# A change to a kernel

A Trainium2 kernel in Tile for eight cores. Each change is traced through the code before it is run; then its result is given, and at the end why.

## The inputs

From the reference program:

~~~python
kernel_name = 'mk_rec_standalone_d1_rec_r8_aebe8f'
_drawn_inputs = setup_float32
def setup_float32(seed: int=0):
    np.random.seed(seed)
    _w = jnp.asarray
    def _rec_inputs():
        import jax
        import jax.numpy as jnp
        _rk = jax.random.key(0)
        r_w_features = jax.random.uniform(jax.random.fold_in(_rk, 1), (1024, 5120), jnp.float32, 0.0, 1)
        r_b_features = jax.random.uniform(jax.random.fold_in(_rk, 2), (1024, 5120), jnp.float32, 0.0, 1)
        r_white_to_move = jax.random.uniform(jax.random.fold_in(_rk, 3), (1024, 1), jnp.float32, 0.0, 0.999707)
        return (r_w_features, r_b_features, r_white_to_move)
    r_w_features, r_b_features, r_white_to_move = _rec_inputs()
    def _L0_rec_setup():
        import jax, jax.numpy as jnp
        import numpy as np
        INPUT_LAYER_SIZE = 5120
        L1, L2, L3 = (256, 32, 32)
        key = jax.random.key(0)
        ks = jax.random.split(key, 12)
        B = 512
        w_features = jax.random.uniform(ks[0], (B, INPUT_LAYER_SIZE), dtype=jnp.float32)
        b_features = jax.random.uniform(ks[1], (B, INPUT_LAYER_SIZE), dtype=jnp.float32)
        white_to_move = jax.random.uniform(ks[2], (B, 1), dtype=jnp.float32)
        s_in = 1.0 / np.sqrt(INPUT_LAYER_SIZE)
        s1 = 1.0 / np.sqrt(2 * L1)
        s2 = 1.0 / np.sqrt(L2)
        s3 = 1.0 / np.sqrt(L3)
        W_in = jax.random.uniform(ks[3], (L1, INPUT_LAYER_SIZE), jnp.float32, -s_in, s_in)
        b_in = jax.random.uniform(ks[4], (L1,), jnp.float32, -s_in, s_in)
        W1 = jax.random.uniform(ks[5], (L2, 2 * L1), jnp.float32, -s1, s1)
        b1 = jax.random.uniform(ks[6], (L2,), jnp.float32, -s1, s1)
        W2 = jax.random.uniform(ks[7], (L3, L2), jnp.float32, -s2, s2)
        b2 = jax.random.uniform(ks[8], (L3,), jnp.float32, -s2, s2)
        W3 = jax.random.uniform(ks[9], (1, L3), jnp.float32, -s3, s3)
        b3 = jax.random.uniform(ks[10], (1,), jnp.float32, -s3, s3)
        return {'w_features': w_features, 'b_features': b_features, 'white_to_move': white_to_move, 'W_in': W_in, 'b_in': b_in, 'W1': W1, 'b1': b1, 'W2': W2, 'b2': b2, 'W3': W3, 'b3': b3}
    _L0_rec_all = _L0_rec_setup()
    _L0_rec_in = {k: v for k, v in _L0_rec_all.items() if k in ('W_in', 'b_in', 'W1', 'b1', 'W2', 'b2', 'W3', 'b3')}
    del _L0_rec_all
    return {'r_w_features': r_w_features, 'r_b_features': r_b_features, 'r_white_to_move': r_white_to_move, 'L0_rec_W_in': _L0_rec_in['W_in'], 'L0_rec_b_in': _L0_rec_in['b_in'], 'L0_rec_W1': _L0_rec_in['W1'], 'L0_rec_b1': _L0_rec_in['b1'], 'L0_rec_W2': _L0_rec_in['W2'], 'L0_rec_b2': _L0_rec_in['b2'], 'L0_rec_W3': _L0_rec_in['W3'], 'L0_rec_b3': _L0_rec_in['b3']}
def setup_float32(seed=0):
    import zlib
    import numpy as np
    out = dict(_drawn_inputs(seed))
    spreads = {}
    factors = {}
    for name, (base, spread) in spreads.items():
        noise = np.random.default_rng([zlib.crc32(name.encode()), seed]).standard_normal(out[name].shape)
        drawn = base * np.exp(spread * noise) if base else spread * noise
        out[name] = jnp.asarray(drawn.astype(out[name].dtype))
    for name, factor in factors.items():
        out[name] = (out[name] * factor).astype(out[name].dtype)
    return out
def setup_inputs():
    return {k: jnp.asarray(v).astype(jnp.bfloat16) for k, v in setup_float32(0).items()}
~~~

## The kernel

This version passes the check below.

~~~python
import concourse.bass as bass
import concourse.tile as tile
from concourse import mybir
from concourse.libnrt import (
    PhysicalAddress,
    get_dma_mask_from_physical,
    logical_to_physical_core_id,
)
from concourse.masks import make_identity
BF = mybir.dt.bfloat16
F32 = mybir.dt.float32
ALU = mybir.AluOpType
AF = mybir.ActivationFunctionType
POOL = mybir.EngineType.Pool
KG = ("core_b", "hbm")
PE = mybir.EngineType.PE
def input_shard_spec():
    return {
        "r_w_features": ("core_a", KG),
        "r_b_features": ("core_a", KG),
        "L0_rec_W_in": (None, KG),
    }
def _peer(arm, rank):
    first = arm.logical - arm.logical % 8
    return logical_to_physical_core_id(first + rank, arm.node_id_4 & 1, trn_type="TRN2")
def _pick(mask, taken, n):
    got = [e for e in range(16) if (mask >> e) & 1 and not (taken >> e) & 1][:n]
    assert len(got) == n
    return sum(1 << e for e in got)
def kernel(tc, ins, outs):
    nc = tc.nc
    feats = (ins["r_w_features"], ins["r_b_features"])
    W = ins["L0_rec_W_in"]
    t = ins["r_white_to_move"]
    out = outs[0]
    NB = 5
    NC = 8
    GROUPS = ((0, 1, 2), (3, 4), (5, 6))
    NG = len(GROUPS)
    QR = 16
    GR = [QR * len(cs) for cs in GROUPS]
    with (
        tc.sbuf_pool(name="sb", bufs=1) as sb,
        tc.psum_pool(name="acc", bufs=3) as acc,
        tc.psum_pool(name="ps", bufs=1) as ps,
        tc.manual_schedule(),
    ):
        def load(dst, src):
            nc.sync.dma_start(out=dst, in_=src.rearrange("r (a k) -> a r k", a=4))
        WN = [sb.tile([128, 1280], BF, name=f"WN{h}") for h in range(2)]
        FN = [[sb.tile([128, 640], BF, name=f"FN{c}_{x}") for x in range(2)] for c in range(NC)]
        WT = [sb.tile([128, NB, 128], F32, name=f"WT{h}") for h in range(2)]
        FT = [sb.tile([128, NB, 128], F32, name=f"FT{c}") for c in range(NC)]
        def load_w(h):
            load(WN[h][:], W[128 * h : 128 * h + 128])
        def load_f(c):
            for x in range(2):
                load(FN[c][x][:], feats[x][64 * c : 64 * c + 64])
        load_w(0)
        load_f(0)
        load_w(1)
        for c in (1, 2, 3, 4, 7, 5, 6):
            load_f(c)
        zer = sb.tile([128, 512], BF, name="zer")
        nc.vector.memset(zer[:], 0.0)
        ones = sb.tile([1, 256], BF, name="ones")
        nc.vector.memset(ones[:], 1.0)
        dump = sb.tile([1, 256], BF, name="dump")
        nc.scalar.activation(out=dump[:], in_=ones[:], func=AF.Copy)
        def warm(n):
            wps = acc.tile([128, 2, 128], F32, name="pa")
            for i in range(n):
                nc.tensor.matmul(wps[:], zer[:, 0:128], zer[:, 0:256], start=True, stop=True)
        warm(20)
        rvL = [sb.tile([128, 8, 128], BF, name=f"rvL{i}") for i in range(2)]
        fin = sb.tile([1, 1024], BF, name="fin")
        h2 = [sb.tile([33, 128], BF, name=f"h2{i}") for i in range(3)]
        h3 = [sb.tile([33, 128], BF, name=f"h3{i}") for i in range(3)]
        for i in range(2):
            nc.scalar.activation(out=rvL[i][:], in_=zer[:].unsqueeze(1).to_broadcast([128, 2, 512]), func=AF.Copy)
        nc.scalar.activation(out=fin[:], in_=zer[0:1].unsqueeze(1).to_broadcast([1, 2, 512]), func=AF.Copy)
        for i in range(3):
            nc.vector.memset(h2[i][:], 1.0)
            nc.vector.memset(h3[i][:], 1.0)
        ident = sb.tile([128, 128], BF, name="ident")
        make_identity(nc, ident[:])
        nident = sb.tile([128, 128], BF, name="nident")
        nc.scalar.activation(out=nident[:], in_=ident[:], func=AF.Copy, scale=-1.0)
        hident = sb.tile([128, 128], BF, name="hident")
        nc.scalar.activation(out=hident[:], in_=ident[:], func=AF.Copy, scale=0.5)
        g = nc.gpsimd
        bin_ = sb.tile([128, 2], BF, name="bin")
        with nc.allow_non_contiguous_dma(reason="256 biases"):
            g.dma_start(out=bin_[:], in_=ins["L0_rec_b_in"][:].rearrange("(h p) -> p h", h=2))
        b4 = sb.tile([128, 2], F32, name="b4")
        pid = g.partition_id()
        half = (pid // 4) * 512
        tN = sb.tile([128, 2], BF, name="tN")
        tNf = sb.tile([128, 2], F32, name="tNf")
        with nc.allow_non_contiguous_dma(reason="64 rows"):
            g.dma_start(
                out=tN[:],
                in_=t[bass.ds(half + 448, 64), :].rearrange("(i u) o -> o i u", u=2).to_broadcast([4, 32, 2]),
            )
        tO = sb.tile([128, 112], BF, name="tO")
        tO2 = sb.tile([128, 32], F32, name="tO2")
        tq = t[bass.ds(half + (pid % 4) * 16, 7 * 64), :].rearrange("(c r) o -> o c r", r=64)
        g.dma_start(out=tO[:].rearrange("p (c i) -> p c i", i=16), in_=tq[:, :, 0:16].to_broadcast([128, 7, 16]))
        brow = sb.tile([1, 256], BF, name="brow")
        g.dma_start(out=brow[:], in_=ins["L0_rec_b_in"][:].unsqueeze(0))
        b1row = sb.tile([1, 32], BF, name="b1row")
        g.dma_start(out=b1row[:], in_=ins["L0_rec_b1"][:].unsqueeze(0))
        W1N = sb.tile([32, 512], BF, name="W1N")
        g.dma_start(out=W1N[:], in_=ins["L0_rec_W1"][:, :])
        W1T = sb.tile([128, 4, 32], BF, name="W1T")
        W2N = sb.tile([32, 32], BF, name="W2N")
        g.dma_start(out=W2N[:], in_=ins["L0_rec_W2"][:, :])
        W2T = sb.tile([33, 32], BF, name="W2T")
        g.dma_start(out=W2T[32:33, :], in_=ins["L0_rec_b2"][:].unsqueeze(0))
        W3T = sb.tile([33, 1], BF, name="W3T")
        with nc.allow_non_contiguous_dma(reason="32 weights"):
            g.dma_start(out=W3T[0:32, :], in_=ins["L0_rec_W3"][:, :].rearrange("o k -> k o"))
        g.dma_start(out=W3T[32:33, :], in_=ins["L0_rec_b3"][:].unsqueeze(0))
        rv = [sb.tile([128, 4, 4 * n], BF, name=f"rv{i}") for i, n in enumerate(GR)]
        def tr_rows(dst, src, n=2):
            nc.vector.transpose(
                out=dst.rearrange("p b (i u) -> p u b i", u=n),
                in_=src.bitcast(F32).rearrange("p (u b j) -> p u b j", u=n, b=NB),
            )
        def tr_w(h):
            tr_rows(WT[h][:], WN[h][:], 4)
        def tr_f(c):
            for x in range(2):
                tr_rows(FT[c][:, :, 64 * x : 64 * x + 64], FN[c][x][:])
        def bf_view(tile_):
            v = tile_[:].rearrange("p b r -> p (b r)").bitcast(BF)
            return v.rearrange("p (b r e) -> p b e r", b=NB, e=2)
        with tc.collective(
            replica_groups=[list(range(8))],
            shared_outs=[v[:] for v in rv] + [v[:] for v in rvL] + [fin[:]],
            sems=NG + 4,
        ) as cc:
            pa = {}
            def mm(c, h):
                if c not in pa:
                    pa[c] = acc.tile([128, 2, 128], F32, name="pa")
                wv, fv = bf_view(WT[h]), bf_view(FT[min(c, 7)])
                n = 128 if c < 7 else 64
                for k in range(2 * NB):
                    b, e = divmod(k, 2)
                    f = fv[:, b, e]
                    if c >= 7:
                        f = f.rearrange("p (x r) -> p x r", x=2)[:, :, 32 * (c - 7) : 32 * (c - 6)]
                    nc.tensor.matmul(pa[c][:, h, 0:n], wv[:, b, e], f, start=(k == 0), stop=(k == 2 * NB - 1))
            def engines(arm, r, dst, n, taken=0):
                return _pick(get_dma_mask_from_physical(_peer(arm, r), _peer(arm, dst)), taken, n)
            def to(arm, dst, mask, src, ap, sem):
                ph = PhysicalAddress.from_phys(_peer(arm, dst))
                return bass.RemoteDMATransfer(
                    dma_engine_mask=mask, srcs=[src], dsts=[bass.Dst(ap, rid=arm.pa.rid, pnc=ph.pnc, write_sem=sem.sem)]
                )
            def send_group(gi, Eg):
                for arm in tc.SwitchCoreId([POOL], n=512):
                    r = arm.logical % 8
                    A, me = divmod(r, 4)
                    taken, tr = 0, []
                    for d in range(4):
                        m = engines(arm, r, 4 * A + d, 4, taken)
                        taken |= m
                        tr.append(to(arm, 4 * A + d, m, Eg[:, d].rearrange("p h x i -> p (h x i)"), rv[gi][:, me], cc.sems[gi]))
                    cc.remote_dma_fused(tr)
            def got_group(gi):
                cc.wait_inc(cc.sems[gi], 16, acquire=[rv[gi][:]])
            ARRIVALS = ((NG, 64), (NG + 1, 64), (NG + 2, 40), (NG + 3, 16))
            def self_signals():
                for arm in tc.SwitchCoreId([POOL], n=512):
                    r = arm.logical % 8
                    if r:
                        me = PhysicalAddress.from_phys(_peer(arm, r)).pnc
                        for i, n in ARRIVALS:
                            while n > 0:
                                k = min(n, 16)
                                cc.remote_sem_update(cc.sems[i], pid=me, routing_id=arm.pa.rid, dma_engine_mask=engines(arm, r, r, k))
                                n -= k
            def send_last(i):
                sem = cc.sems[NG + i]
                for arm in tc.SwitchCoreId([POOL], n=512):
                    r = arm.logical % 8
                    m = engines(arm, r, 0, 8)
                    tr = [to(arm, 0, m, EL[i][:], rvL[i][:, r], sem)]
                    cc.remote_dma_fused(tr)
            def got_last(i):
                cc.wait_inc(cc.sems[NG + i], 64, acquire=[rvL[i][:]])
            def send_y(i, y, chunks):
                n = len(chunks)
                sem = cc.sems[NG + 2 + i]
                for arm in tc.SwitchCoreId([POOL], n=512):
                    r = arm.logical % 8
                    A, me = divmod(r, 4)
                    taken, tr = 0, []
                    for j, c in enumerate(chunks):
                        m = engines(arm, r, 0, 1, taken)
                        taken |= m
                        row = 512 * A + 64 * c + QR * me
                        tr.append(to(arm, 0, m, y[:, QR * j : QR * j + QR], fin[:, row : row + QR], sem))
                    cc.remote_dma_fused(tr)
            def got_y(i, chunks):
                cc.wait_inc(cc.sems[NG + 2 + i], 8 * len(chunks), acquire=[fin[:]])
            E = [sb.tile([128, 4, 2, 2, n], BF, name=f"E{i}") for i, n in enumerate(GR)]
            EL = [sb.tile([128, 128], BF, name=f"EL{i}") for i in range(2)]
            def evac(c, h):
                v = pa[c][:, h]
                gi = [i for i, cs in enumerate(GROUPS) if c in cs][0]
                at = QR * GROUPS[gi].index(c)
                nc.scalar.activation(
                    out=E[gi][:, :, h, :, at : at + QR].rearrange("p q x i -> p x q i"),
                    in_=v.rearrange("p (x q i) -> p x q i", x=2, q=4),
                    func=AF.Identity,
                    bias=b4[:, h : h + 1],
                )
            NR = [GR[0] + GR[1], GR[2], 128]
            S0 = sb.tile([128, 4, NR[0]], F32, name="S0")
            S1 = ps.tile([128, 2, 2, NR[1]], F32, name="S1")
            S2 = ps.tile([128, 4, 2, 2, 32], F32, name="S2")
            s2 = [sb.tile([128, 2, 4 * GR[i]], F32, name=f"s2{i}") for i in range(2)]
            H1 = {2: sb.tile([128, 4, 2, 2, 32], BF, name="h12")}
            Y = [sb.tile([1, NR[i]], BF, name=f"y{i}") for i in range(3)]
            def reduce0(i):
                o = sum(GR[:i])
                eng = (nc.gpsimd, nc.vector)[i]
                eng.tensor_tensor(s2[i][:], rv[i][:, 0:2], rv[i][:, 2:4], ALU.add)
                s2v = s2[i][:].rearrange("p s (x i) -> p s x i", x=4)
                eng.tensor_tensor(S0[:, :, o : o + GR[i]], s2v[:, 0], s2v[:, 1], ALU.add)
            def reduce1():
                for j, wts in enumerate(((ident, nident), (hident, hident))):
                    for x in range(2):
                        for s in range(4):
                            v = rv[2][:, s].rearrange("p (h x i) -> p h x i", h=2, x=2)[:, :, x]
                            nc.tensor.matmul(S1[:, j], wts[x][:], v, start=(x == 0 and s == 0), stop=(x == 1 and s == 3))
            def reduce2(i):
                for A in range(2):
                    for h in range(2):
                        nc.tensor.matmul(
                            S2[:, 2 * h : 2 * h + 2, A, i],
                            brow[:, 128 * h : 128 * h + 128],
                            ones[:, 0:64].rearrange("p (x i) -> p x i", x=2),
                            start=(h == 0),
                            stop=False,
                        )
                    for s in range(4):
                        nc.tensor.matmul(
                            S2[:, :, A, i],
                            ident[:],
                            rvL[i][:, 4 * A + s].rearrange("p (x i) -> p x i", x=4),
                            start=False,
                            stop=(s == 3),
                        )
                nc.vector.tensor_scalar(H1[2][:, :, :, i], S2[:, :, :, i], 0.0, 1.0, ALU.max, ALU.min)
            def mix(i):
                n = NR[i]
                u = sb.tile([128, 2, n], F32, name=f"u{i}")
                a = sb.tile([128, 4, n], BF, name=f"a{i}")
                H1[i] = sb.tile([128, 4, n], BF, name=f"h1{i}")
                if i == 0:
                    Sv = S0[:].rearrange("p (h c) r -> p h c r", c=2)
                    d = sb.tile([128, 2, n], F32, name="d0")
                    nc.vector.tensor_tensor(d[:], Sv[:, :, 0], Sv[:, :, 1], ALU.subtract)
                    nc.vector.tensor_tensor(u[:], d[:], tO[:, 0:n].unsqueeze(1).to_broadcast([128, 2, n]), ALU.mult)
                    nc.vector.tensor_tensor(a[:, 0:2], Sv[:, :, 1], u[:], ALU.add)
                    nc.vector.tensor_tensor(a[:, 2:4], Sv[:, :, 0], u[:], ALU.subtract)
                else:
                    nc.vector.tensor_tensor(u[:], S1[:, 0], tO2[:].unsqueeze(1).to_broadcast([128, 2, n]), ALU.mult)
                    nc.vector.tensor_tensor(a[:, 0:2], S1[:, 1], u[:], ALU.add)
                    nc.vector.tensor_tensor(a[:, 2:4], S1[:, 1], u[:], ALU.subtract)
                nc.vector.tensor_scalar(H1[i][:], a[:], 0.0, 1.0, ALU.max, ALU.min)
            def l1(i):
                n = NR[i]
                p1 = PL[i][0][:, 0:n]
                nc.tensor.matmul(p1, b1row[:], ones[:, 0:n], start=True, stop=False)
                for m in range(4):
                    k = 2 * (m % 2) + m // 2 if i == 2 else m
                    v = H1[i][:, k].rearrange("p a i r -> p (a i r)") if i == 2 else H1[i][:, k]
                    nc.tensor.matmul(p1, W1T[:, m], v, start=False, stop=(m == 3))
                nc.vector.tensor_scalar(h2[i][0:32, 0:n], p1, 0.0, 1.0, ALU.max, ALU.min)
            def l2(i):
                n = NR[i]
                p2 = PL[i][1][:, 0:n]
                nc.tensor.matmul(p2, W2T[:], h2[i][:, 0:n], start=True, stop=True)
                nc.vector.tensor_scalar(h3[i][0:32, 0:n], p2, 0.0, 1.0, ALU.max, ALU.min)
            def l3(i):
                n = NR[i]
                p3 = PL[i][2][0:1, 0:n]
                nc.tensor.matmul(p3, W3T[:], h3[i][:, 0:n], start=True, stop=True)
                nc.vector.tensor_copy(Y[i][:], p3)
            d7 = sb.tile([128, 640], BF, name="d7")
            p7 = sb.tile([128, 640], BF, name="p7")
            X7 = [sb.tile([128, 640], BF, name=f"X7{x}") for x in range(2)]
            PLL = [ps.tile([32, 3, 128], F32, name=f"PL{i}") for i in range(3)]
            PL = [[p[:, j] for j in range(3)] for p in PLL]
            nc.scalar.activation(out=b4[:], in_=bin_[:], func=AF.Copy, scale=0.25)
            nc.scalar.activation(out=tNf[:], in_=tN[:], func=AF.Copy)
            def chunk(c):
                for h in range(2):
                    mm(c, h)
                if c >= 7:
                    nc.scalar.activation(out=EL[c - 7][:].rearrange("p (h r) -> p h r", h=2), in_=pa[c][:, :, 0:64], func=AF.Copy)
                    return
                for h in range(2):
                    evac(c, h)
            self_signals()
            tr_w(0)
            tr_f(0)
            tr_w(1)
            chunk(0)
            for c in (1, 2):
                tr_f(c)
                chunk(c)
            send_group(0, E[0])
            for c in (3, 4):
                tr_f(c)
                chunk(c)
            send_group(1, E[1])
            got_group(0)
            nc.vector.tensor_tensor(d7[:], FN[7][0][:], FN[7][1][:], ALU.subtract)
            for u in range(2):
                k = slice(320 * u, 320 * u + 320)
                nc.scalar.activation(out=p7[:, k], in_=d7[:, k], func=AF.Copy, scale=tNf[:, u : u + 1])
            tr_f(5)
            nc.vector.tensor_tensor(X7[0][:], FN[7][1][:], p7[:], ALU.add)
            nc.vector.tensor_tensor(X7[1][:], FN[7][0][:], p7[:], ALU.subtract)
            tr_f(6)
            for x in range(2):
                tr_rows(FT[7][:, :, 64 * x : 64 * x + 64], X7[x][:])
            nc.vector.tensor_scalar(tO2[:], tO[:, 80:112], 0.5, None, ALU.subtract)
            reduce0(0)
            chunk(5)
            chunk(6)
            send_group(2, E[2])
            chunk(7)
            send_last(0)
            chunk(8)
            send_last(1)
            got_group(1)
            reduce0(1)
            for a in range(4):
                nc.vector.transpose(out=W1T[32 * a : 32 * a + 32], in_=W1N[:].rearrange("o (m a j) -> o a m j", m=4, a=4)[:, a])
            nc.vector.transpose(out=W2T[0:32, :], in_=W2N[:])
            got_group(2)
            got_last(0)
            got_last(1)
            mix(0)
            warm(8)
            reduce1()
            l1(0)
            reduce2(0)
            l2(0)
            mix(1)
            l1(1)
            reduce2(1)
            l3(0)
            l2(1)
            l1(2)
            send_y(0, Y[0], GROUPS[0] + GROUPS[1])
            l3(1)
            l2(2)
            send_y(1, Y[1], GROUPS[2])
            got_y(0, GROUPS[0] + GROUPS[1])
            got_y(1, GROUPS[2])
            l3(2)
            o3 = out[:, :].rearrange("(a r) o -> o a r", a=2)
            nc.sync.dma_start(out=o3[:, :, 448:512], in_=Y[2][:].rearrange("p (a r) -> p a r", a=2))
        nc.scalar.dma_start(out=o3[:, :, 0:448], in_=fin[:].rearrange("p (a r) -> p a r", a=2)[:, :, 0:448])
~~~

## The check

Each version is built for the chip and then run in the instruction-level simulator with its race detector on. The run must end, and the outputs must be finite and agree with the reference within bounds. A version can fail by a data race, a semaphore race, a deadlock, NaN or inf, wrong values, a read of memory that it has not written, or a refusal by the build. The simulator fills memory that was never written with NaN and refuses most reads of bytes that still belong to an earlier tile. Tile gives a tile its slot at its first write; tiles of one tag take their slots in the order in which the code first writes them, while other ready work may be reordered; a deadlock over slots is found when the kernel is built.

## Change 1, to the kernel above

~~~diff
--- before.py
+++ after.py
@@ -82,6 +82,8 @@
         for i in range(3):
             nc.vector.memset(h2[i][:], 1.0)
             nc.vector.memset(h3[i][:], 1.0)
+        nil = sb.tile([128, 32], BF, name="nil")
+        nc.vector.memset(nil[:], 0.0)
         ident = sb.tile([128, 128], BF, name="ident")
         make_identity(nc, ident[:])
         nident = sb.tile([128, 128], BF, name="nident")
@@ -137,7 +139,7 @@
             return v.rearrange("p (b r e) -> p b e r", b=NB, e=2)
         with tc.collective(
             replica_groups=[list(range(8))],
-            shared_outs=[v[:] for v in rv] + [v[:] for v in rvL] + [fin[:]],
+            shared_outs=[v[:] for v in rv] + [v[:] for v in rvL] + [fin[:], nil[:]],
             sems=NG + 4,
         ) as cc:
             pa = {}
@@ -171,17 +173,19 @@
                     cc.remote_dma_fused(tr)
             def got_group(gi):
                 cc.wait_inc(cc.sems[gi], 16, acquire=[rv[gi][:]])
-            ARRIVALS = ((NG, 64), (NG + 1, 64), (NG + 2, 40), (NG + 3, 16))
             def self_signals():
+                la, lb, y0, y1 = cc.sems[NG : NG + 4]
                 for arm in tc.SwitchCoreId([POOL], n=512):
                     r = arm.logical % 8
                     if r:
                         me = PhysicalAddress.from_phys(_peer(arm, r)).pnc
-                        for i, n in ARRIVALS:
-                            while n > 0:
-                                k = min(n, 16)
-                                cc.remote_sem_update(cc.sems[i], pid=me, routing_id=arm.pa.rid, dma_engine_mask=engines(arm, r, r, k))
-                                n -= k
+                        for n, sems in ((16, (la, lb, y0, y1)), (16, (la, lb, y0)), (8, (la, lb, y0)), (8, (la, lb)), (16, (la, lb))):
+                            m = engines(arm, r, r, n)
+                            tell = [bass.Dst(rid=arm.pa.rid, pnc=me, write_sem=s.sem) for s in sems]
+                            first = bass.Dst(nil[:, 16:32], rid=arm.pa.rid, pnc=me, write_sem=sems[0].sem)
+                            cc.remote_dma_fused(
+                                [bass.RemoteDMATransfer(dma_engine_mask=m, srcs=[nil[:, 0:16]], dsts=[first], tell=tell[1:])]
+                            )
             def send_last(i):
                 sem = cc.sems[NG + i]
                 for arm in tc.SwitchCoreId([POOL], n=512):
@@ -316,15 +320,16 @@
                 tr_f(c)
                 chunk(c)
             send_group(0, E[0])
-            for c in (3, 4):
-                tr_f(c)
-                chunk(c)
-            send_group(1, E[1])
-            got_group(0)
+            tr_f(3)
+            chunk(3)
+            tr_f(4)
             nc.vector.tensor_tensor(d7[:], FN[7][0][:], FN[7][1][:], ALU.subtract)
             for u in range(2):
                 k = slice(320 * u, 320 * u + 320)
                 nc.scalar.activation(out=p7[:, k], in_=d7[:, k], func=AF.Copy, scale=tNf[:, u : u + 1])
+            chunk(4)
+            send_group(1, E[1])
+            got_group(0)
             tr_f(5)
             nc.vector.tensor_tensor(X7[0][:], FN[7][1][:], p7[:], ALU.add)
             nc.vector.tensor_tensor(X7[1][:], FN[7][0][:], p7[:], ALU.subtract)
~~~

### Trace

1. The hunks in order.
 - Setup: new SBUF tile `nil`, [128, 32] BF (64 bytes per partition), its own tag, memset to 0.0 on the Vector engine.
 - Collective: `nil[:]` joins `shared_outs`; `sems=NG + 4` is unchanged.
 - `self_signals`: `ARRIVALS` and the `remote_sem_update` loop go. Five `remote_dma_fused` calls per nonzero core replace them, copying `nil[:, 0:16]` to `nil[:, 16:32]` on the same core and raising the semaphores NG..NG+3.
 - Main sequence: the loop over chunks 3 and 4 is unrolled. `d7` and `p7` move before `chunk(4)`, and `send_group(1, E[1])` and `got_group(0)` come after it.

2. Who writes `nil` before the first read? `nc.vector.memset(nil[:], 0.0)` covers all 32 columns and precedes the collective. The source `nil[:, 0:16]` is a local tile read, for which Tile makes the Pool-issued DMA wait on the memset. The destination, columns 16..31, is disjoint from the source. No NaN is read and no source is overwritten.

3. Could the memset race with the remote write into columns 16..31? The same DMA has to wait for the memset because of its source read, and the memset is one instruction over both halves. Every writer of this core's `nil` is this core itself, because `me` is `_peer(arm, r)` of the arm's own rank. That pair is ordered.

4. Semaphore totals. With one increment per engine on each named semaphore, the five trips have n = 16, 16, 8, 8, 16.
 - `la` is in all five: 16+16+8+8+16 = 64.
 - `lb` is in all five: 64.
 - `y0` is in the first three: 16+16+8 = 40.
 - `y1` is in the first only: 16.
 These equal the removed table `((NG, 64), (NG + 1, 64), (NG + 2, 40), (NG + 3, 16))`. The waits are 64 in `got_last`, `8 * 5` = 40 and `8 * 2` = 16 in `got_y`. NG is 3, so `cc.sems[NG : NG + 4]` is four entries, sems 3 to 6, out of seven.

5. Is `sems[0]` signalled twice, once by `first` and once by `tell`? `tell` is built over all of `sems`, but `tell=tell[1:]` drops the first. In trip 1 that is la by the data destination and lb, y0, y1 by tells. In trip 5 it is la by data and lb by tell. No double count.

6. Can another increment meet these waits on a nonzero core? `send_last` and `send_y` target rank 0 only (`to(arm, 0, ...)`), and `if r:` keeps rank 0 from signalling itself here. Rank 0 gets 8 cores × 8 engines = 64 for each `got_last`, 8 × 5 = 40 and 8 × 2 = 16. Each wait stands at the full total of its semaphore, so partial mixtures cannot satisfy it early.

7. Engine masks. `engines(arm, r, r, n)` uses `taken=0` each time, so trips 1, 2 and 5 take 16 engines, and trips 3 and 4 take the lowest 8 of the local mask. `_pick` asserted 16 for the same pair in the old code, where `k = min(n, 16)` reached 16. 128 partitions divide as 8 per engine on 16 and 16 per engine on 8. Each row is 32 bytes; SBUF to SBUF is legal for a DMA.

8. Destinations of the five trips. Each one has `first = bass.Dst(nil[:, 16:32], ...)` with `me` the same core. So five DMAs name the same 128 × 32 bytes. Is anything ordering write k+1 after write k? Between trips the code only picks a mask and builds descriptors; there is no `cc.wait_inc`, no acquire and no consumer of `nil[:, 16:32]`. The first waits on la, lb, y0 and y1 come far later, in `got_last` and `got_y`.

9. Does the queue order them? The calls are issued in order from Pool, but the Trainium skill, in its page on DMA, states that two DMAs through the same engine are not ordered: a later descriptor's completion guarantees the earlier one's read, not its write, and nothing orders DMAs across the 16 engines. Between trips 2 and 3 the number of engines falls from 16 to 8, so a given partition need not even be written by the same engine. The strongly ordered semaphore write follows earlier data of its engine, but no instruction waits on that semaphore before the next trip is issued.

10. Could Tile supply the wait on its own? The destination is a `Dst` of a remote transfer. The passing code treats such landings through semaphore plus `acquire=[...]`, as in `cc.wait_inc(cc.sems[gi], 16, acquire=[rv[gi][:]])`. For `nil` no such acquire is printed. Whether the builder records a remote write to one's own core as a local write is not shown, and no printed line makes it do so.

11. Did earlier transfers repeat a destination? `send_group` writes `rv[gi][:, me]`, a slot per sender; `send_last` writes `rvL[i][:, r]`, a slot per rank; `send_y` writes distinct 16-wide pieces of `fin`. The old self signals wrote no data at all. The five writes to one slice are therefore a new kind of overlap. All write zeros, so values are harmless, yet the accesses are write against write on the same bytes.

12. The moved block. `d7` on Vector reads `FN[7]`, loaded after chunk 4 and before 5 and 6 in `for c in (1, 2, 3, 4, 7, 5, 6)`. `p7` on ScalarE needs `d7` and `tNf`, the latter written by ScalarE before `self_signals`. Then the evacuations of `chunk(4)` follow `p7` on ScalarE. Does a cycle arise? `d7` depends only on loads, and `tr_f(4)` sits ahead of it on Vector, so `chunk(4)` matmuls are not held by `p7`. The tag `pa` keeps its order 3, 4, 5, with three slots; chunk 3's evacuations precede `p7`. No cycle.

13. Pool order: `send_group(1)` then `got_group(0)` remains as before, and `reduce0(0)` still follows. `X7` still follows both `p7` halves and `FT[7]` follows `X7`. `E[1]` is complete before `send_group(1)` because `chunk(4)` precedes it. This hunk closes.

14. Operand forms: `bass.Dst(rid=..., pnc=..., write_sem=...)` without an AP and the `tell` argument appear nowhere in the passing code; the Trainium skill does not say whether they are accepted, so no finding rests on them. Space grows by 64 bytes per partition, PSUM by nothing.

15. Weighing. Semaphore sums, masks and the reordered mix hold. The open fault is in `self_signals`: on each of the seven nonzero cores five unwaited DMAs write `nil[:, 16:32]`, on every schedule, with no line ordering them. A race detector that treats DMA writes as the skill page states should report it early. The chance to pass lies in the detector accepting same-queue order or the builder adding a wait. The forecast is a data race on `nil`.

Verdict before the run: it fails with a data race (chance of passing: 37 in 100).

### Result

The version failed with a data race.

~~~text
concourse.bass_interp.WorkerRaceCondition: Worker process crashed during simulation: 6 (exit code 1), 8 (exit code 1)
Worker 6 raised bass_rust.RaceCondition: Multi-core race on nil_196: prior op issued by core 5, current op issued by core 5 (detected on core 5)
WRITE(nil_196) without proper synchronization with prior op WRITE(nil_196) that updates collective_3_88 to 16, but this WRITE only waited on collective_3_88 >= 0. A wait for one of the told semaphores that prove the prior op would also order them; core 5 semaphore 105: arrival value 16, this WRITE is ordered after 0; core 5 semaphore 106: arrival value 16, this WRITE is ordered after 0; core 5 semaphore 107: arrival value 16, this WRITE is ordered after 0 (semaphore values counted in increments since the start of the program).
Prior Instruction I-277 :  PL RemoteDMAHostgenTriggerAnt wait:S[monotonic_255]>=R[Pool_monotonic_255_cnt] out=[dt.bfloat16@nil_196_set+16:[[32, 128], [1, 16]]] in=[dt.bfloat16@nil_196_set:[[32, 128], [1, 16]]] local_sem_update=SyncUpdate(sync_type='semaphore', id=129, ant_name='DMAHOSTGEN1_88', update_mode='sem-add-imm', update_value=16, update_reg=None) dma_engine_masks=[65535, 65535] alu_ops=[0, 0] n_srcs=[1, 0] n_dsts=[1, 3] dst_core_ids=[3, 3, 3, 3] dst_routing_ids=[0, 0, 0, 0] dst_write_sems=[104, 105, 106, 107] dst_write_sem_names=['collective_3_88', 'collective_4_88', 'collective_5_88', [cut]
[cut]
~~~

## Trying a fix

Steps 8 to 11 found it: the prior and current WRITE(nil_196) on core 5 are self-signal trips landing in columns 16 to 31, the first carrying collective_3_88 to 16, the later ordered only after 0. Each trip needs its own landing columns.

~~~diff
--- before.py
+++ after.py
@@ -83,5 +83,5 @@
             nc.vector.memset(h2[i][:], 1.0)
             nc.vector.memset(h3[i][:], 1.0)
-        nil = sb.tile([128, 32], BF, name="nil")
+        nil = sb.tile([128, 96], BF, name="nil")
         nc.vector.memset(nil[:], 0.0)
         ident = sb.tile([128, 128], BF, name="ident")
@@ -180,8 +180,8 @@
                     if r:
                         me = PhysicalAddress.from_phys(_peer(arm, r)).pnc
-                        for n, sems in ((16, (la, lb, y0, y1)), (16, (la, lb, y0)), (8, (la, lb, y0)), (8, (la, lb)), (16, (la, lb))):
+                        for j, (n, sems) in enumerate(((16, (la, lb, y0, y1)), (16, (la, lb, y0)), (8, (la, lb, y0)), (8, (la, lb)), (16, (la, lb)))):
                             m = engines(arm, r, r, n)
                             tell = [bass.Dst(rid=arm.pa.rid, pnc=me, write_sem=s.sem) for s in sems]
-                            first = bass.Dst(nil[:, 16:32], rid=arm.pa.rid, pnc=me, write_sem=sems[0].sem)
+                            first = bass.Dst(nil[:, 16 * j + 16 : 16 * j + 32], rid=arm.pa.rid, pnc=me, write_sem=sems[0].sem)
                             cc.remote_dma_fused(
                                 [bass.RemoteDMATransfer(dma_engine_mask=m, srcs=[nil[:, 0:16]], dsts=[first], tell=tell[1:])]
~~~

Five trips now land in columns 16 to 95 of the 96, one 16-column piece each, and all read columns 0 to 15, so no two of them write the same bytes. The single memset still covers source and landings. The totals stay 64, 64, 40 and 16, and `nil` grows by 128 bytes per partition. The remaining risk is a second fault hidden by the first, in the told semaphores or the moved `d7` and `p7` block. Chance of passing: 85 in 100.

The patched version passed the check.

The run confirms that separate landing columns close the race and that the totals of 64, 64, 40 and 16 still meet the waits; it was not run on a chip. The patch cures the overlap and adds no order, so the five transfers may still overlap in time. It gives up 128 bytes per partition. A completion wait between trips would also have ordered the writes. The moved `d7` and `p7` block passed only together with the rest.

## Why change 1 failed

A DMA write after another DMA's write to the same bytes must be ordered after the first one's completion. The rule is in the message and in the Trainium skill's page on DMA, which says that one engine does not order a later DMA after an earlier DMA's write, and that nothing orders DMAs across engines. Before the change these lines were safe because `remote_sem_update` carried no data.

On a chip the five writes carry the same zeros into bytes that nothing reads, and the semaphore totals do not depend on their order, so only the checker objects.

The trace in hindsight. The forecast was right, for the right cause. Steps 8 and 9 decided it and hold. Step 10 left open whether the builder adds a wait; the message settles it, since the later write was ordered only after 0. Step 4's sums hold, as the patched version's pass bears out. Step 14's doubt about `tell` is settled too: the program was built, and the prior instruction lists four destinations.

To carry over. When a signal without data is replaced by a remote DMA that carries a dummy payload, check that each transfer in flight has its own destination bytes or that a wait on the previous one's semaphore precedes it.
